# A change to a kernel

A Trainium2 kernel in raw Bass. Each change is traced through the code before it is run; then its result is given, and at the end why.

## The inputs

From the reference program:

~~~python
kernel_name = 'mk_perceiver_d1_seqx_r4_1ae3d5'
~~~

The reference program's inputs, by name, type and shape:

~~~text
x: float32 [2, 64, 256]
ctx_1024: float32 [2, 1024, 256]
L0_xattn_Wq: float32 [256, 1024]
L0_xattn_Wkv: float32 [256, 2048]
L0_xattn_null_key: float32 [64]
L0_xattn_null_value: float32 [64]
L0_xattn_Wout: float32 [1024, 256]
L0_xattn_bout: float32 [256]
L0_attn_Wq: float32 [256, 256]
L0_attn_Wk: float32 [256, 256]
L0_attn_Wv: float32 [256, 512]
L0_attn_Wg: float32 [256, 512]
L0_attn_Wgk1: float32 [256, 16]
L0_attn_Wgk2: float32 [16, 256]
L0_attn_bgk2: float32 [256]
L0_attn_Wo: float32 [512, 256]
L0_attn_g_norm_weight: float32 [128]
L0_ffn_wg: float32 [256, 8]
L0_ffn_fc1_w: float32 [8, 1024, 256]
L0_ffn_fc1_b: float32 [8, 1024]
L0_ffn_fc2_w: float32 [8, 1024, 256]
L0_ffn_fc2_b: float32 [8, 256]
L0_ffn_ln_gamma: float32 [256]
L0_ffn_ln_beta: float32 [256]
~~~

## The kernel

This version passes the check below. Parts that the changes do not touch are left out, as marked.

~~~python
from contextlib import ExitStack
import numpy as np
import concourse.bass as bass
from concourse import mybir
F32 = mybir.dt.float32
F32R = mybir.dt.float32r
U32 = mybir.dt.uint32
ALU = mybir.AluOpType
ACT = mybir.ActivationFunctionType
AX = mybir.AxisListType
P = 128
B, S, D = 2, 64, 256
NK = 1024
# ... lines 14 to 26 stand in the diff
GATE_NORM = 16.0
E, FH = 8, 1024
FC = FH // P
N_TOK = B * S
CAP = 2 * int(1.25 * ((N_TOK + E - 1) // E))
SLOTS = 64
# ... lines 33 to 39 stand in the diff
    t = np.arange(P)
    c[:, C_EYE:C_EYE + P] = np.eye(P)
# ... lines 42 to 49 stand in the diff
        cols = t[right]
        same = block[:, None] == block[None, cols]
        c[:, C_MASK + n * 64:C_MASK + (n + 1) * 64] = same & ~right[:, None]
        u, at = t[:, None], t[None, :]
        in_right = (u >= edge[None, :]) & (u <= at)
# ... lines 55 to 58 left out
def block_kernel(nc, a, out):
    with ExitStack() as whole:
        def sem(name):
            return whole.enter_context(nc.semaphore(name))
        def alloc(stack, name, shape, dt=F32):
            return stack.enter_context(nc.sbuf_tensor(name, shape, dt))
        ps = whole.enter_context(nc.psum_tensor("ps", [P, 8, 512], F32))
        def keep(name, shape, dt=F32):
            return alloc(whole, name, shape, dt)
        const = keep("const", [P, C_WIDTH])
        eye = const[:, C_EYE:C_EYE + P]
# ... lines 70 to 77 stand in the diff
        xn = keep("xn", [P, D])
        xnT = keep("xnT", [P, DC, P])
        bout = keep("bout", [P, D])
        gamma = keep("gamma", [P, D])
        beta = keep("beta", [P, D])
        gnorm = keep("gnorm", [P, LDV])
        stat = keep("stat", [P, 4, 16])
# ... lines 85 to 87 left out
        w_lg = keep("w_lg", [P, DC, LH * LDV])
        w_lo = keep("w_lo", [P, LH, D])
        w_gk1 = keep("w_gk1", [P, DC, LR])
        w_gk2 = keep("w_gk2", [32, LH * LDK])
        w_route = keep("w_route", [P, DC, E])
# ... lines 93 to 127 stand in the diff
        for e in range(E):
            w1.append(keep(f"w1_{e}", [P, DC, FH]))
            w2.append(keep(f"w2_{e}", [P, FC, D]))
        lin = ExitStack()
        lqT = alloc(lin, "lqT", [P, 2, 2, P])
        lkT = alloc(lin, "lkT", [P, 2, P])
        lowT = alloc(lin, "lowT", [32, P])
        gate = alloc(lin, "gate", [P, 4, LH * LDK])
        lv = alloc(lin, "lv", [P, LH * LDV])
# ... lines 137 to 143 stand in the diff
        lstat = alloc(lin, "lstat", [P, 4, LH])
        lin.close()
        moe = whole
        rt = alloc(moe, "rt", [P, 16, 8])
# ... lines 148 to 152 left out
        xd = alloc(moe, "xd", [P, DC, E * SLOTS])
        hid = alloc(moe, "hid", [P, FH])
        hu = alloc(moe, "hu", [P, FC, 2, CAP])
        ht = alloc(moe, "ht", [P, FC, 2, CAP])
        hT = alloc(moe, "hT", [P, 2, FC, 2, SLOTS])
# ... lines 158 to 167 stand in the diff
        ld_small = sem("ld_small")
        ld_exp = [sem(f"ld_exp{e}") for e in range(E)]
        st_out = sem("st_out")
        dve_seq = sem("dve_seq")
        act_seq = sem("act_seq")
        var_ready = sem("var_ready")
        rstd_ready = sem("rstd_ready")
        xn_ready = sem("xn_ready")
# ... lines 176 to 181 stand in the diff
        nk_tanh = sem("nk_tanh")
        null_psum = sem("null_psum")
        null_ready = sem("null_ready")
        wk_high = sem("wk_high")
        wk_ready = sem("wk_ready")
        ctxT_high = sem("ctxT_high")
# ... lines 188 to 193 stand in the diff
        el_ready = sem("el_ready")
# ... lines 195 to 205 stand in the diff
        low_ready = sem("low_ready")
        logit_psum = sem("logit_psum")
        qk_psum = sem("qk_psum")
        qk_ready = sem("qk_ready")
# ... lines 210 to 224 left out
        lr_ready = sem("lr_ready")
# ... lines 226 to 250 left out
        out_ready = sem("out_ready")
        units = [(b, c, g) for b in range(B) for c in range(NC) for g in range(G)]
        NU = len(units)
        STEPS = NU * KT
# ... lines 255 to 260 stand in the diff
            def load_chunk(n):
                b, c = n // NC, n % NC
# ... lines 263 to 286 stand in the diff
            sp.dma_start(gnorm[:], rows("gnorm")).then_inc(ld_small, 16)
            sp.dma_start(b1[:], a["b1"]).then_inc(ld_small, 16)
            for e in range(E):
                half = SLOTS * (e % 2)
                sp.dma_start(b2[half:half + SLOTS, e // 2, :],
                             a["b2"][e:e + 1, :].broadcast_to([SLOTS, D])).then_inc(ld_small, 16)
            sp.dma_start(w_v[:], a["Wkv"][:, INNER:2 * INNER].rearrange("(c p) n -> p c n", p=P)).then_inc(ld_wv, 16)
            sp.dma_start(w_out[:], chunked("Wout")).then_inc(ld_wv, 16)
            load_chunk(2)
            sp.dma_start(w_lq[:], chunked("lWq")).then_inc(ld_lin, 16)
            sp.dma_start(w_lk[:], chunked("lWk")).then_inc(ld_lin, 16)
            sp.dma_start(w_lv[:], chunked("lWv")).then_inc(ld_lin, 16)
            sp.dma_start(w_lg[:], chunked("lWg")).then_inc(ld_lin, 16)
            sp.dma_start(w_lo[:], chunked("lWo")).then_inc(ld_lin, 16)
# ... lines 301 to 315 stand in the diff
                    sp.wait_ge(wo_psum, 1)
                sp.dma_start(w1[e][:], a["fc1T"][e].rearrange("(c p) n -> p c n", p=P)).then_inc(ld_exp[e], 16)
                sp.dma_start(w2[e][:], a["fc2"][e].rearrange("(c p) n -> p c n", p=P)).then_inc(ld_exp[e], 16)
            sp.wait_ge(out_ready, 1)
            sp.dma_start(out, fin[:, 2, :]).then_inc(st_out, 16)
# ... lines 321 to 343 stand in the diff
            def link(ins):
                seq[0] += 1
                ins.then_inc(act_seq, 1)
                act.wait_ge(act_seq, seq[0])
# ... lines 348 to 377 stand in the diff
                if s >= NE:
                    act.wait_ge(esum_ready, s - NE + 1)
                    act.wait_ge(mix_done, s - NE + 1)
                nc.scalar.activation(ex[:, r], ps[:, S_BANK + s % 2], ACT.Exp, scale=DH ** -0.5)
                nc.scalar.activation(ex_h[:, r], ps[:, S_BANK + s % 2], ACT.Exp, scale=DH ** -0.5).then_inc(e_ready, 1)
                if s + KT < STEPS:
# ... lines 384 to 391 stand in the diff
            link(nc.scalar.activation(gate[:, 0], ps[:, 3, 0:D], ACT.Abs))
            link(nc.scalar.activation(gate[:, 1], gate[:, 0], ACT.Exp, scale=-1.0))
            nc.scalar.activation(gate[:, 2], gate[:, 1], ACT.Ln, bias=1.0).then_inc(gln_ready, 1)
# ... lines 395 to 397 left out
            for pair in range(2):
                act.wait_ge(dec_psum, pair + 1)
                bank = (6, 2)[pair]
                src = ps[:, bank:bank + 2, :].rearrange("p a n -> p (a n)")[:, 0:NL * P]
                nc.scalar.activation(decay[:, pair].rearrange("p l t -> p (l t)"), src, ACT.Exp,
                                     scale=1.0 / GATE_NORM).then_inc(dec_ready, 1)
            act.wait_ge(g_psum, 1)
            nc.scalar.activation(silu[:, 0], ps[:, 5], ACT.Tanh, scale=0.5).then_inc(gtanh_ready, 1)
# ... lines 406 to 412 left out
            nc.scalar.activation(rt[:, 2], rt[:, 1], ACT.Exp, accum_out=rt[:, 3, 0:1]).then_inc(rexp_ready, 1)
            act.wait_ge(xd_psum, 2)
            copy(xd[:, 1], ps[:, 5], xd_ready)
            for n in range(E // 2):
# ... lines 417 to 421 left out
                for half in range(2):
# ... lines 423 to 425 left out
                    nc.scalar.activation(ht[:, 4 * half:4 * half + 4], hu[:, 4 * half:4 * half + 4], ACT.Tanh,
                                         scale=0.5).then_inc(ht_ready, 1)
# ... lines 428 to 431 left out
        def _(dve):
            V = nc.vector
            seq = [0]
            def link(ins):
                seq[0] += 1
                ins.then_inc(dve_seq, 1)
                dve.wait_ge(dve_seq, seq[0])
            def norm_stats(n, src):
                link(V.bn_stats(stat[:, n, 0:6], src))
                link(V.bn_aggr(stat[:, n, 6:8], stat[:, n, 0:6]))
                V.tensor_scalar(stat[:, n, 8:9], stat[:, n, 7:8], LN_EPS, None, ALU.add).then_inc(var_ready, 1)
            def normalise(n, dst, src):
                dve.wait_ge(rstd_ready, n + 1)
                return V.tensor_scalar(dst, src, stat[:, n, 6:7], stat[:, n, 9:10], ALU.subtract, ALU.mult)
# ... lines 446 to 495 stand in the diff
                r = s % NE
                dve.wait_ge(e_ready, s + 1)
# ... lines 498 to 537 stand in the diff
            for r in range(2):
                rows = slice(64 * r, 64 * r + 64)
                V.tensor_scalar(lqT[rows, :, r, :], qk[rows, 0], LDK ** -0.5, None, ALU.mult).then_inc(qk_ready, 1)
            V.tensor_copy(lkT[:], qk[:, 1]).then_inc(qk_ready, 1)
# ... lines 542 to 545 left out
            for pair in range(2):
                dve.wait_ge(dec_ready, pair + 1)
                V.tensor_tensor(kx[:, pair], decay[:, pair],
                                lkT[:, pair].unsqueeze(1).broadcast_to([P, NL, P]), ALU.mult).then_inc(kx_ready, 1)
                for n, half in enumerate(LEVELS):
# ... lines 551 to 558 stand in the diff
            for n, half in enumerate(LEVELS):
                dve.wait_ge(lev_psum, 2 + n // 2)
                src = ps[:, (1, 6, 7)[n // 2], 256 * (n % 2):256 * (n % 2) + 256].rearrange("p (h m l) -> p h m l", h=LH, l=half)
                mask = const[:, C_MASK + 64 * n:C_MASK + 64 * n + 64].bitcast(U32).rearrange("p (m l) -> p m l", l=half)
                mask = mask.unsqueeze(1).broadcast_to([P, LH, 64 // half, half])
# ... lines 564 to 572 left out
            V.scalar_tensor_tensor(out=lo[:, 1].rearrange("p (h d) -> p h d", d=LDV),
                                   in0=silu[:, 1].rearrange("p (h d) -> p h d", d=LDV), scalar=0.5,
                                   in1=gnorm[:].unsqueeze(1).broadcast_to([P, LH, LDV]), op0=ALU.mult,
                                   op1=ALU.mult).then_inc(v_ready, 1)
            dve.wait_ge(sq_ready, 1)
            link(V.tensor_reduce(lstat[:, 0], lo[:, 0].rearrange("p (h d) -> p h d", d=LDV), AX.X, ALU.add))
            V.tensor_scalar(lstat[:, 1], lstat[:, 0], 1.0 / LDV, LN_EPS, ALU.mult, ALU.add).then_inc(ms_ready, 1)
            dve.wait_ge(lr_ready, 1)
# ... lines 581 to 584 left out
            V.tensor_tensor(lo[:, 0], lo[:, 2], lo[:, 1], ALU.mult).then_inc(lo_ready, 1)
# ... lines 586 to 589 left out
            V.tensor_tensor(x2[:], x2[:], beta[:], ALU.add).then_inc(x2_ready, 1)
# ... lines 591 to 611 left out
            V.scalar_tensor_tensor(out=onehot[:], in0=slot_no, scalar=slot[1], in1=onehot[:], op0=ALU.is_equal,
                                   op1=ALU.add).then_inc(oh_ready, 1)
# ... lines 614 to 619 left out
            link(V.tensor_scalar(rt[:, 13, 0:2], rt[:, 11, 0:2], rt[:, 12, 2:3], None, ALU.mult))
            dve.wait_ge(xd_psum, 1)
            V.tensor_copy(xd[:, 0], ps[:, 3]).then_inc(xd_ready, 1)
            dve.wait_ge(oh_ready, 1)
            link(V.tensor_scalar(gated[:], slot_no, slot[0], rt[:, 13, 0:1], ALU.is_equal, ALU.mult))
# ... lines 625 to 631 stand in the diff
                    dve.wait_ge(hidT_psum, 2 * n + half + 1)
                    if n >= 1:
                        dve.wait_ge(hT_ready, 2 * (n - 1) + half + 1)
                    bias = b1[:, 2 * n:2 * n + 2, chunks].rearrange("p e c -> p c e").unsqueeze(3)
                    V.tensor_tensor(hu[:, chunks],
                                    ps[:, 6 + half].rearrange("p (c e s) -> p c e s", c=4, e=2)[:, :, :, 0:CAP],
                                    bias.broadcast_to([P, 4, 2, CAP]), ALU.add).then_inc(hu_ready, 1)
                for half in range(2):
# ... lines 640 to 643 left out
                    V.scalar_tensor_tensor(out=hT[:, n % 2, chunks, :, 0:CAP], in0=ht[:, chunks], scalar=1.0,
                                           in1=hu[:, chunks], op0=ALU.add, op1=ALU.mult).then_inc(hT_ready, 1)
            def rows_out(n):
# ... lines 647 to 649 left out
                V.scalar_tensor_tensor(out=ysb[:, n % 2], in0=ps[:, 2, 0:D], scalar=0.5, in1=b2[:, n],
                                       op0=ALU.mult, op1=ALU.add).then_inc(y_ready, 1)
# ... lines 652 to 660 left out
            dve.wait_ge(c_psum, E // 2)
# ... lines 662 to 666 left out
            V.tensor_tensor(fin[:, 2], fin[:, 0], x2[:], ALU.add).then_inc(out_ready, 1)
        @block.tensor
        def _(pe):
            MM = nc.tensor.matmul
# ... lines 671 to 675 left out
            def split_product(dst, lhs, rhs, start, stop):
                parts = [(0, 0), (0, 1), (1, 0)]
                for m, (i, j) in enumerate(parts):
# ... lines 679 to 706 stand in the diff
                b, c, g = units[u]
                n = b * NC + c
                pe.wait_ge(el_ready, s + 1)
                pe.wait_ge(ctx_ready, n + 1)
                if b == 1 and c == 0 and t == 0:
                    pe.wait_ge(mixT_ready, DC * (g + 1))
                for half in range(DC):
                    cols = slice(half * P, (half + 1) * P)
                    last = split_product(ps[:, mix_bank(half, g)], [x[:, n % 2, t, cols] for x in (ctx_h, ctx_l)],
# ... lines 716 to 760 stand in the diff
                for c in range(DC):
                    last = MM(ps[:, 1 + j // 4, (j % 4) * P:(j % 4 + 1) * P], w_q[:, c, j * P:(j + 1) * P],
# ... lines 763 to 770 stand in the diff
                last = MM(ps[0:H, 3, 0:P], null_kt[:, j], qT[:, j], start=j == 0, stop=j == NPAIR - 1)
# ... lines 772 to 801 stand in the diff
            for w, weight in enumerate((w_lq, w_lk)):
                for j in range(2):
                    for c in range(DC):
                        last = MM(ps[:, 1, (2 * w + j) * P:(2 * w + j + 1) * P], weight[:, c, j * P:(j + 1) * P],
# ... lines 806 to 808 left out
            MM(ps[:, 3, 0:LH * LDK], lowT[0:LR + 1], w_gk2[0:LR + 1], start=True, stop=True).then_inc(logit_psum, 1)
# ... lines 810 to 816 left out
            for pair in range(2):
                bank = (6, 2)[pair]
                lhs = gate[:, 3, pair * P:(pair + 1) * P]
                MM(ps[:, bank], lhs, const[:, C_DECAY:C_DECAY + 512], start=True, stop=True)
# ... lines 821 to 837 stand in the diff
            pe.wait_ge(v_ready, 1)
            for h in range(LH):
                last = MM(ps[:, 2, h * LDV:(h + 1) * LDV], att[:, h], lv[:, h * LDV:(h + 1) * LDV], start=True,
# ... lines 841 to 856 left out
            MM(ps[:, 2, 0:2 * E], strict, pick[:].rearrange("p k e -> p (k e)"), start=True, stop=False,
               skip_group_check=True)
            MM(ps[:, 2, E:2 * E], ones, pick[:, 0], start=False, stop=True, skip_group_check=True).then_inc(loc_psum, 1)
            pe.wait_ge(oh_ready, 1)
            for c in range(DC):
                MM(ps[:, (3, 5)[c]], xn[:, c * P:(c + 1) * P], onehot[:], start=True, stop=True).then_inc(xd_psum, 1)
# ... lines 863 to 893 left out
            def combine(n):
# ... lines 895 to 897 left out
                MM(ps[:, 4, 0:D], gatedT[:, n], ysb[:, n % 2], start=n == 0, stop=n == E // 2 - 1).then_inc(c_psum, 1)
# ... lines 899 to 924 left out
def kernel(**inputs):
# ... lines 926 to 935 left out
    null_k = np.zeros((P, NPAIR, H), np.float32)
    null_v = np.zeros((H, INNER), np.float32)
    for h in range(H):
        rows = slice(DH * (h % 2), DH * (h % 2) + DH)
# ... lines 940 to 952 left out
~~~

## The check

Each version is built for the chip and then run in the instruction-level simulator with its race detector on. The run must end, and the outputs must be finite and agree with the reference within bounds. A version can fail by a data race, a semaphore race, a deadlock, NaN or inf, wrong values, a read of memory that it has not written, or a refusal by the build. The simulator fills memory that was never written with NaN and refuses most reads of bytes that still belong to an earlier tile.

## Change 1, to the kernel above

~~~diff
--- before.py
+++ after.py
@@ -14,13 +14,14 @@
 H, DH = 16, 64
 INNER = H * DH
 DC = D // P
-CK = 512
+CK = 256
 NC = NK // CK
 KT = CK // P
 G = 2
 HG = H // G
 PG = HG // 2
 NPAIR = H // 2
+PK = PG // KT
 LH, LDK, LDV, LR = 4, 64, 128, 16
 LEVELS = [32, 16, 8, 4, 2, 1]
 NL = len(LEVELS)
@@ -33,7 +34,7 @@
 LN_EPS = 1e-5
 GATE_EPS = 1.1920929e-07
 assert B * S == P and CAP <= SLOTS
-C_EYE, C_STRICT, C_ONES, C_IOTA8, C_ROWONE, C_MASK, C_DECAY, C_SLOT = 0, 128, 256, 384, 392, 400, 784, 1552
+C_EYE, C_ONES, C_STRICT, C_IOTA8, C_MASK, C_DECAY, C_SLOT = 0, 128, 256, 384, 392, 776, 1544
 C_WIDTH = C_SLOT + E * SLOTS
 def shape_constants():
     c = np.zeros((P, C_WIDTH), np.float32)
@@ -42,8 +43,6 @@
     c[:, C_STRICT:C_STRICT + P] = t[:, None] < t[None, :]
     c[:, C_ONES:C_ONES + P] = 1.0
     c[:, C_IOTA8:C_IOTA8 + E] = np.arange(E)
-    c[:, C_ROWONE] = LN_EPS
-    c[:, C_ROWONE + 1] = -0.5
     for n, half in enumerate(LEVELS):
         block, right = t // (2 * half), t // half % 2 == 1
         edge = block * 2 * half + half
@@ -70,8 +69,8 @@
         strict = const[:, C_STRICT:C_STRICT + P]
         ones = const[:, C_ONES:C_ONES + P]
         iota8 = const[:, C_IOTA8:C_IOTA8 + E]
-        minus_half = const[:, C_ROWONE + 1:C_ROWONE + 2]
         slot_no = const[:, C_SLOT:C_SLOT + E * SLOTS]
+        minus_half = keep("minus_half", [P, LH])
         x0 = keep("x0", [P, D])
         x1 = keep("x1", [P, D])
         x2 = keep("x2", [P, D])
@@ -93,35 +92,38 @@
         b1 = keep("b1", [P, E, FC])
         b2 = keep("b2", [P, E // 2, D])
         attn_a = ExitStack()
+        w_k_stage = alloc(attn_a, "w_k_stage", [P, G, DC, INNER // G])
+        stage_t = alloc(attn_a, "stage_t", [P, 2, DC, CK])
+        stage_n = alloc(attn_a, "stage_n", [P, 2, KT, D])
+        w_k_h = alloc(attn_a, "w_k_h", [P, G, DC, INNER // G], F32R)
+        w_k_l = alloc(attn_a, "w_k_l", [P, G, DC, INNER // G], F32R)
         ctxT_h = alloc(attn_a, "ctxT_h", [P, 2, DC, CK], F32R)
         ctxT_l = alloc(attn_a, "ctxT_l", [P, 2, DC, CK], F32R)
-        w_k_h = alloc(attn_a, "w_k_h", [P, DC, INNER], F32R)
-        w_k_l = alloc(attn_a, "w_k_l", [P, DC, INNER], F32R)
-        stage_t = alloc(attn_a, "stage_t", [P, 2, DC, CK])
-        stage_n = alloc(attn_a, "stage_n", [P, 2, KT, D])
-        keys = alloc(attn_a, "keys", [P, 2 * PG, CK])
+        keys = alloc(attn_a, "keys", [P, 2, PK, CK])
+        keys_h = alloc(attn_a, "keys_h", [P, 2, PG, CK], F32R)
+        keys_l = alloc(attn_a, "keys_l", [P, 2, PG, CK], F32R)
         ctx_h = alloc(attn_a, "ctx_h", [P, 2, KT, D], F32R)
         ctx_l = alloc(attn_a, "ctx_l", [P, 2, KT, D], F32R)
         NE = 4
-        ex = alloc(attn_a, "ex", [P, NE, CK])
-        ex_h = alloc(attn_a, "ex_h", [P, NE, CK], F32R)
-        ex_l = alloc(attn_a, "ex_l", [P, NE, CK], F32R)
-        q_blk = alloc(attn_a, "q_blk", [P, NPAIR, B, P])
+        ex = alloc(attn_a, "ex", [P, NE, 512])
+        ex_h = alloc(attn_a, "ex_h", [P, NE, 512], F32R)
+        ex_l = alloc(attn_a, "ex_l", [P, NE, 512], F32R)
+        q_h = alloc(attn_a, "q_h", [P, NPAIR, B, P], F32R)
+        q_l = alloc(attn_a, "q_l", [P, NPAIR, B, P], F32R)
+        alloc(attn_a, "unused", [P, 1024])
         attn_b = ExitStack()
         w_v = alloc(attn_b, "w_v", [P, DC, INNER])
         w_out = alloc(attn_b, "w_out", [P, FC, D])
         mixT = alloc(attn_b, "mixT", [P, DC, H, B, S])
         ex_sum = alloc(attn_b, "ex_sum", [P, H, B, S])
         w_q = mixT[:, 0].rearrange("p h b s -> p (h b s)").rearrange("p (c n) -> p c n", c=DC)
-        null_v = alloc(attn_b, "null_v", [H, INNER])
+        null_v = alloc(attn_b, "null_v", [P, INNER])
         null_k = alloc(attn_b, "null_k", [P, NPAIR, H])
         null_kt = alloc(attn_b, "null_kt", [P, NPAIR, H])
-        null_ex = alloc(attn_b, "null_ex", [H, P])
+        null_ex = alloc(attn_b, "null_ex", [P, P])
         qT = alloc(attn_b, "qT", [P, NPAIR, P])
-        mixed = alloc(attn_b, "mixed", [P, INNER])
         mixedT = alloc(attn_b, "mixedT", [P, FC, P])
-        den = alloc(attn_b, "den", [P, H])
-        w_k_stage = keys[:, 2 * PG - 4:2 * PG, :].rearrange("p (g c) n -> p g c n", g=G)
+        share = alloc(attn_b, "share", [P, G, PG, P])
         attn_b.close()
         attn_a.close()
         w1, w2 = [], []
@@ -137,7 +139,7 @@
         silu = alloc(lin, "silu", [P, 2, LH * LDV])
         decay = alloc(lin, "decay", [P, 2, NL, P])
         kx = alloc(lin, "kx", [P, 2, NL, P])
-        qx = alloc(lin, "qx", [P, 2, 2, NL, 64])
+        qx = alloc(lin, "qx", [P, 2, NL, 2, 64])
         att = alloc(lin, "att", [P, LH, P])
         lo = alloc(lin, "lo", [P, 3, LH * LDV])
         loT = alloc(lin, "loT", [P, LH, P])
@@ -158,10 +160,15 @@
         ysb = alloc(moe, "ysb", [P, 2, D])
         fin = alloc(moe, "fin", [P, 3, D])
         ld_x = sem("ld_x")
+        ld_eye = sem("ld_eye")
         ld_const = sem("ld_const")
+        null_sums = sem("null_sums")
+        half_ready = sem("half_ready")
+        q_high = sem("q_high")
         ld_wq = sem("ld_wq")
-        ld_wk = [sem(f"ld_wk{g}") for g in range(G)]
+        ld_wk = [[sem(f"ld_wk{g}{d}") for d in range(DC)] for g in range(G)]
         ld_ctx = [sem(f"ld_ctx{n}") for n in range(B * NC)]
+        ld_ctxT = [sem(f"ld_ctxT{n}") for n in range(B * NC)]
         ld_null = sem("ld_null")
         ld_wv = sem("ld_wv")
         ld_lin = sem("ld_lin")
@@ -176,6 +183,7 @@
         xnT_psum = sem("xnT_psum")
         xnT_ready = sem("xnT_ready")
         zero_ready = sem("zero_ready")
+        zero_ql = sem("zero_ql")
         q_psum = sem("q_psum")
         q_tanh = sem("q_tanh")
         q_ready = sem("q_ready")
@@ -188,6 +196,7 @@
         ctxT_ready = sem("ctxT_ready")
         ctx_ready = sem("ctx_ready")
         k_psum = sem("k_psum")
+        k_tanh = sem("k_tanh")
         k_ready = sem("k_ready")
         s_psum = sem("s_psum")
         e_ready = sem("e_ready")
@@ -195,11 +204,10 @@
         esum_ready = sem("esum_ready")
         mix_done = sem("mix_done")
         mixT_ready = sem("mixT_ready")
+        mixT_half = sem("mixT_half")
         den_psum = sem("den_psum")
         o_psum = sem("o_psum")
         o_ready = sem("o_ready")
-        oT_psum = sem("oT_psum")
-        oT_ready = sem("oT_ready")
         wo_psum = sem("wo_psum")
         x1_ready = sem("x1_ready")
         low_psum = sem("low_psum")
@@ -255,6 +263,10 @@
         def mix_bank(half, g):
             return 2 * half + g
         K_BANK, S_BANK = 4, 6
+        def den_bank(g):
+            return (4, 6)[g]
+        def value_bank(g):
+            return (5, 7)[g]
         block = whole.enter_context(nc.Block())
         @block.sync
         def _(sp):
@@ -263,24 +275,29 @@
                 if n >= 2:
                     sp.wait_ge(ctx_ready, n - 1)
                 cols = slice(b * NK + c * CK, b * NK + (c + 1) * CK)
-                sp.dma_start(stage_t[:, n % 2], a["ctxT"][:, cols].rearrange("(c p) n -> p c n", p=P)).then_inc(ld_ctx[n], 16)
-                sp.dma_start(stage_n[:, n % 2], a["ctx"][cols, :].rearrange("(t p) d -> p t d", p=P)).then_inc(ld_ctx[n], 16)
+                sp.dma_start(stage_t[:, n % 2], a["ctxT"][:, cols].rearrange("(c p) n -> p c n", p=P)).then_inc(ld_ctxT[n], 16)
+                if n:
+                    sp.dma_start(stage_n[:, n % 2], a["ctx"][cols, :].rearrange("(t p) d -> p t d", p=P)).then_inc(ld_ctx[n], 16)
             def load_wk(g):
-                sp.dma_start(w_k_stage[:, g],
-                             a["Wkv"][:, g * 512:(g + 1) * 512].rearrange("(c p) n -> p c n", p=P)).then_inc(ld_wk[g], 16)
+                for d in range(DC):
+                    sp.dma_start(w_k_stage[:, g, d],
+                                 a["Wkv"][d * P:(d + 1) * P, g * 512:(g + 1) * 512]).then_inc(ld_wk[g][d], 16)
             def chunked(name, p=P):
                 return a[name].rearrange("(c p) n -> p c n", p=p)
             def rows(name, n=P):
                 return a[name].rearrange("(o d) -> o d", o=1).broadcast_to([n, a[name].shape[0]])
             sp.dma_start(x0[:], a["x"]).then_inc(ld_x, 16)
+            sp.dma_start(const[:, 0:C_STRICT], a["const"][:, 0:C_STRICT]).then_inc(ld_eye, 16)
+            load_chunk(0)
             load_wk(0)
-            sp.dma_start(const[:], a["const"]).then_inc(ld_const, 16)
-            load_chunk(0)
             sp.dma_start(w_q, chunked("Wq")).then_inc(ld_wq, 16)
+            sp.dma_start(null_k[:], a["null_k"]).then_inc(ld_null, 16)
+            sp.dma_start(stage_n[:, 0], a["ctx"][0:CK, :].rearrange("(t p) d -> p t d", p=P)).then_inc(ld_ctx[0], 16)
             load_wk(1)
-            sp.dma_start(null_v[:], a["null_v"]).then_inc(ld_null, 16)
-            sp.dma_start(null_k[:], a["null_k"]).then_inc(ld_null, 16)
             load_chunk(1)
+            sp.wait_ge(zero_ready, 3)
+            sp.dma_start(null_v[0:H], a["null_v"]).then_inc(ld_null, 16)
+            sp.dma_start(const[:, C_STRICT:], a["const"][:, C_STRICT:]).then_inc(ld_const, 16)
             sp.dma_start(bout[:], rows("bout")).then_inc(ld_small, 16)
             sp.dma_start(gamma[:], rows("gamma")).then_inc(ld_small, 16)
             sp.dma_start(beta[:], rows("beta")).then_inc(ld_small, 16)
@@ -301,15 +318,14 @@
             sp.dma_start(w_gk1[:], chunked("Wgk1")).then_inc(ld_lin, 16)
             sp.dma_start(w_gk2[0:LR + 1], a["Wgk2b"]).then_inc(ld_lin, 16)
             sp.dma_start(w_route[:], chunked("wg")).then_inc(ld_lin, 16)
-            load_chunk(3)
+            for n in range(3, B * NC):
+                load_chunk(n)
             for e in range(E):
                 if e == 0:
+                    sp.wait_ge(ctx_ready, B * NC)
+                if e == 1:
                     sp.wait_ge(k_psum, STEPS)
                 if e == 2:
-                    sp.wait_ge(ctx_ready, B * NC)
-                if e == 3:
-                    sp.wait_ge(s_psum, STEPS)
-                if e == 4:
                     sp.wait_ge(mix_done, STEPS)
                     sp.wait_ge(esum_ready, STEPS)
                 if e == 7:
@@ -321,23 +337,33 @@
             sp.wait_ge(st_out, 16)
         @block.gpsimd
         def _(pool):
-            nc.gpsimd.memset(q_blk[:], 0.0).then_inc(zero_ready, 1)
-            pool.wait_ge(ld_const, 16)
+            nc.gpsimd.memset(minus_half[:], -0.5).then_inc(half_ready, 1)
+            pool.wait_ge(half_ready, 1)
             for n in range(3):
                 pool.wait_ge(var_ready, n + 1)
-                nc.gpsimd.tensor_tensor(stat[:, n, 9:10], stat[:, n, 8:9], minus_half, ALU.pow).then_inc(rstd_ready, 1)
+                nc.gpsimd.tensor_tensor(stat[:, n, 9:10], stat[:, n, 8:9], minus_half[:, 0:1], ALU.pow).then_inc(rstd_ready, 1)
                 if n == 0:
+                    nc.gpsimd.memset(q_h[:].bitcast(F32), 0.0).then_inc(zero_ready, 1)
+                    nc.gpsimd.memset(null_ex[:], 0.0).then_inc(zero_ready, 1)
+                    nc.gpsimd.memset(null_v[:], 0.0).then_inc(zero_ready, 1)
+                    nc.gpsimd.memset(ex_sum[:], 0.0).then_inc(zero_ready, 1)
+                    pool.wait_ge(zero_ready, 4)
+                    pool.wait_ge(null_ready, 1)
+                    pool.wait_ge(ld_eye, 16)
+                    nc.gpsimd.tensor_tensor(ex_sum[0:H].rearrange("p h b q -> p h (b q)"),
+                                            null_ex[0:H].unsqueeze(1).broadcast_to([H, H, P]),
+                                            eye[0:H, 0:H].unsqueeze(2).broadcast_to([H, H, P]),
+                                            ALU.mult).then_inc(null_sums, 1)
                     pool.wait_ge(wo_psum, 1)
                     nc.gpsimd.memset(lowT[:], 1.0).then_inc(zero_ready, 1)
                     nc.gpsimd.memset(lqT[:], 0.0).then_inc(zero_ready, 1)
                 if n == 1:
                     pool.wait_ge(ms_ready, 1)
-                    nc.gpsimd.tensor_tensor(lstat[:, 2], lstat[:, 1], minus_half.broadcast_to([P, LH]),
-                                            ALU.pow).then_inc(lr_ready, 1)
+                    nc.gpsimd.tensor_tensor(lstat[:, 2], lstat[:, 1], minus_half[:], ALU.pow).then_inc(lr_ready, 1)
                     pool.wait_ge(lw_psum, 1)
                     nc.gpsimd.memset(hT[:], 0.0).then_inc(zero_ready, 1)
             pool.wait_ge(var_ready, 4)
-            nc.gpsimd.tensor_tensor(stat[:, 3, 9:10], stat[:, 3, 8:9], minus_half, ALU.pow).then_inc(rstd_ready, 1)
+            nc.gpsimd.tensor_tensor(stat[:, 3, 9:10], stat[:, 3, 8:9], minus_half[:, 0:1], ALU.pow).then_inc(rstd_ready, 1)
         @block.scalar
         def _(act):
             seq = [0]
@@ -348,30 +374,40 @@
             def copy(dst, src, done):
                 nc.scalar.activation(dst, src, ACT.Copy).then_inc(done, 1)
             def split_wk(g):
-                act.wait_ge(ld_wk[g], 16)
-                copy(w_k_h[:, :, g * 512:(g + 1) * 512], w_k_stage[:, g], wk_high)
+                for d in range(DC):
+                    act.wait_ge(ld_wk[g][d], 16)
+                    copy(w_k_h[:, g, d], w_k_stage[:, g, d], wk_high)
             def keys_tanh(kp):
-                u = kp // PG
+                u, i = divmod(kp, KT)
                 act.wait_ge(k_psum, kp + 1)
-                if kp == PG:
-                    act.wait_ge(wk_ready, G)
+                if kp >= 2:
+                    act.wait_ge(k_ready, kp - 1)
                 if u >= 2:
                     act.wait_ge(s_psum, KT * (u - 1))
-                nc.scalar.activation(keys[:, kp % (2 * PG)], ps[:, K_BANK + kp % 2], ACT.Tanh).then_inc(k_ready, 1)
+                src = ps[:, K_BANK + kp % 2].rearrange("p (j n) -> p j n", j=PK)
+                nc.scalar.activation(keys[:, kp % 2], src, ACT.Tanh)
+                nc.scalar.activation(keys_h[:, u % 2, PK * i:PK * (i + 1)], src, ACT.Tanh).then_inc(k_tanh, 1)
+            act.wait_ge(ld_ctxT[0], 16)
+            copy(ctxT_h[:, 0], stage_t[:, 0], ctxT_high)
             split_wk(0)
-            act.wait_ge(ld_ctx[0], 32)
-            copy(ctxT_h[:, 0], stage_t[:, 0], ctxT_high)
-            split_wk(1)
-            act.wait_ge(ld_null, 32)
+            act.wait_ge(ld_null, 16)
             nc.scalar.activation(null_kt[:], null_k[:], ACT.Tanh).then_inc(nk_tanh, 1)
+            keys_tanh(0)
             for j in range(2):
                 act.wait_ge(q_psum, j + 1)
-                nc.scalar.activation(qT[:, 4 * j:4 * j + 4], ps[:, 1 + j].rearrange("p (j t) -> p j t", t=P),
-                                     ACT.Tanh).then_inc(q_tanh, 1)
-                for kp in range(2 * j, 2 * j + 2):
-                    keys_tanh(kp)
+                src = ps[:, 1 + j].rearrange("p (j t) -> p j t", t=P)
+                nc.scalar.activation(qT[:, 4 * j:4 * j + 4], src, ACT.Tanh).then_inc(q_tanh, 1)
+                if j == 0:
+                    act.wait_ge(zero_ready, 1)
+                for r in range(2):
+                    rows = slice(64 * r, 64 * r + 64)
+                    nc.scalar.activation(q_h[rows, 4 * j:4 * j + 4, :, S * r:S * r + S],
+                                         src[rows].rearrange("p j (b q) -> p j b q", b=B), ACT.Tanh).then_inc(q_high, 1)
+            split_wk(1)
+            keys_tanh(1)
+            act.wait_ge(zero_ready, 2)
             act.wait_ge(null_psum, 1)
-            nc.scalar.activation(null_ex[:], ps[0:H, 3, 0:P], ACT.Exp, scale=DH ** -0.5).then_inc(null_ready, 1)
+            nc.scalar.activation(null_ex[0:H], ps[0:H, 3, 0:P], ACT.Exp, scale=DH ** -0.5).then_inc(null_ready, 1)
             for s in range(STEPS):
                 act.wait_ge(s_psum, s + 1)
                 r = s % NE
@@ -384,8 +420,9 @@
                     keys_tanh(s + KT)
             act.preload_act_table_set("natural_log_exp_and_others")
             for g in range(G):
-                act.wait_ge(oT_psum, g + 1)
-                copy(mixedT[:, 4 * g:4 * g + 4], ps[:, 0].rearrange("p (c t) -> p c t", t=P), oT_ready)
+                act.wait_ge(mix_done, STEPS - (G - 1 - g) * KT)
+                copy(mixT[:, 1, HG * g:HG * (g + 1), B - 1, :],
+                     ps[:, mix_bank(1, g)].rearrange("p (h q) -> p h q", q=S), mixT_half)
             act.wait_ge(xnT_psum, 2)
             copy(xnT[:], ps[:, 0, 0:DC * P].rearrange("p (c t) -> p c t", c=DC), xnT_ready)
             act.wait_ge(logit_psum, 1)
@@ -446,50 +483,60 @@
             def low_part(dst, full, high):
                 return V.tensor_tensor(dst, full, high.bitcast(F32), ALU.subtract)
             def split_wk(g):
-                dve.wait_ge(wk_high, g + 1)
-                cols = slice(g * 512, (g + 1) * 512)
-                low_part(w_k_l[:, :, cols], w_k_stage[:, g], w_k_h[:, :, cols]).then_inc(wk_ready, 1)
+                for d in range(DC):
+                    dve.wait_ge(wk_high, DC * g + d + 1)
+                    low_part(w_k_l[:, g, d], w_k_stage[:, g, d], w_k_h[:, g, d]).then_inc(wk_ready, 1)
             def split_ctxT(n):
                 r = n % 2
                 if n == 0:
                     dve.wait_ge(ctxT_high, 1)
                 else:
-                    dve.wait_ge(ld_ctx[n], 32)
+                    dve.wait_ge(ld_ctxT[n], 16)
                     if n >= 2:
-                        dve.wait_ge(k_psum, G * PG * (n - 1))
+                        dve.wait_ge(k_psum, G * KT * (n - 1))
                     link(V.tensor_copy(ctxT_h[:, r], stage_t[:, r]))
                 low_part(ctxT_l[:, r], stage_t[:, r], ctxT_h[:, r]).then_inc(ctxT_ready, 1)
             def split_ctx(n):
                 r = n % 2
-                dve.wait_ge(ld_ctx[n], 32)
+                dve.wait_ge(ld_ctx[n], 16)
                 if n >= 2:
                     dve.wait_ge(mix_done, G * KT * (n - 1))
                 link(V.tensor_copy(ctx_h[:, r], stage_n[:, r]))
                 low_part(ctx_l[:, r], stage_n[:, r], ctx_h[:, r]).then_inc(ctx_ready, 1)
-            def evacuate(u):
+            def split_keys(kp):
+                u, i = divmod(kp, KT)
+                dve.wait_ge(k_tanh, kp + 1)
+                if u >= 2:
+                    dve.wait_ge(s_psum, KT * (u - 1))
+                pairs = slice(PK * i, PK * (i + 1))
+                low_part(keys_l[:, u % 2, pairs], keys[:, kp % 2], keys_h[:, u % 2, pairs]).then_inc(k_ready, 1)
+            def evacuate(u, halves=DC):
                 b, c, g = units[u]
                 dve.wait_ge(mix_done, KT * (u + 1))
-                for half in range(DC):
+                for half in range(halves):
                     V.tensor_copy(mixT[:, half, HG * g:HG * (g + 1), b, :],
                                   ps[:, mix_bank(half, g)].rearrange("p (h q) -> p h q", q=S)).then_inc(mixT_ready, 1)
+            V.memset(q_l[:].bitcast(F32), 0.0).then_inc(zero_ql, 1)
             dve.wait_ge(ld_x, 16)
             norm_stats(0, x0[:])
             normalise(0, xn[:], x0[:]).then_inc(xn_ready, 1)
+            split_ctxT(0)
             split_wk(0)
-            split_ctxT(0)
             dve.wait_ge(xnT_psum, 1)
             V.tensor_copy(xnT[:], ps[:, 0, 0:DC * P].rearrange("p (c t) -> p c t", c=DC)).then_inc(xnT_ready, 1)
-            split_wk(1)
+            split_keys(0)
+            dve.wait_ge(zero_ql, 1)
             for j in range(2):
-                dve.wait_ge(q_tanh, j + 1)
-                dve.wait_ge(zero_ready, 1)
                 for r in range(2):
-                    V.tensor_copy(q_blk[64 * r:64 * r + 64, 4 * j:4 * j + 4, :, S * r:S * r + S],
-                                  qT[64 * r:64 * r + 64, 4 * j:4 * j + 4].rearrange("p j (b q) -> p j b q", b=B)
-                                  ).then_inc(q_ready, 1)
+                    rows, cols = slice(64 * r, 64 * r + 64), slice(S * r, S * r + S)
+                    dve.wait_ge(q_high, 2 * j + r + 1)
+                    low_part(q_l[rows, 4 * j:4 * j + 4, :, cols],
+                             qT[rows, 4 * j:4 * j + 4].rearrange("p j (b q) -> p j b q", b=B),
+                             q_h[rows, 4 * j:4 * j + 4, :, cols]).then_inc(q_ready, 1)
+                if j == 0:
+                    split_wk(1)
+            split_keys(1)
             split_ctx(0)
-            dve.wait_ge(ld_small, 16 * (5 + E))
-            V.tensor_tensor(x1[:], x0[:], bout[:], ALU.add).then_inc(x1_ready, 1)
             for s in range(STEPS):
                 u, t = divmod(s, KT)
                 b, c, g = units[u]
@@ -498,40 +545,42 @@
                 if s >= NE:
                     dve.wait_ge(mix_done, s - NE + 1)
                 low_part(ex_l[:, r], ex[:, r], ex_h[:, r]).then_inc(el_ready, 1)
+                if s + KT < STEPS:
+                    split_keys(s + KT)
                 total = ex_sum[:, HG * g:HG * (g + 1), b, :]
                 tile = ex[:, r].rearrange("p (h q) -> p h q", q=S)
-                if c == 0 and t == 0:
-                    V.tensor_copy(total, tile).then_inc(esum_ready, 1)
+                if s == 0:
+                    dve.wait_ge(null_sums, 1)
                 else:
                     dve.wait_ge(esum_ready, s)
-                    V.tensor_tensor(total, total, tile, ALU.add).then_inc(esum_ready, 1)
+                V.tensor_tensor(total, total, tile, ALU.add).then_inc(esum_ready, 1)
                 n = b * NC + c
-                if g == 0 and n + 1 < B * NC:
-                    if t == 1:
+                if t == 0 and n + 1 < B * NC:
+                    if g == 0:
                         split_ctxT(n + 1)
-                if g == 1 and n + 1 < B * NC and t == 2:
-                    split_ctx(n + 1)
-                if t == 2 and u >= 1 and units[u - 1][1] == NC - 1:
-                    evacuate(u - 1)
+                    else:
+                        split_ctx(n + 1)
+                if t == 0 and u >= 2 and units[u - 2][1] == NC - 1:
+                    evacuate(u - 2)
             def finish_group(g):
                 dve.wait_ge(den_psum, g + 1)
-                cols = slice(HG * g, HG * (g + 1))
-                bank = (5, 6)[g]
-                link(V.reciprocal(den[:, cols], ps[:, bank, 0:HG]))
+                link(V.reciprocal(share[:, g], ps[:, den_bank(g)].rearrange("p (j t) -> p j t", t=P)))
                 dve.wait_ge(o_psum, g + 1)
-                V.tensor_tensor(mixed[:, 512 * g:512 * (g + 1)].rearrange("p (h d) -> p h d", d=DH),
-                                ps[:, K_BANK + g].rearrange("p (h d) -> p h d", d=DH),
-                                den[:, cols].unsqueeze(2).broadcast_to([P, HG, DH]), ALU.mult).then_inc(o_ready, 1)
+                V.tensor_tensor(mixedT[:, PG * g:PG * (g + 1)], ps[:, value_bank(g)].rearrange("p (j t) -> p j t", t=P),
+                                share[:, g], ALU.mult).then_inc(o_ready, 1)
+            evacuate(NU - 2, 1)
             finish_group(0)
-            evacuate(NU - 1)
+            evacuate(NU - 1, 1)
+            dve.wait_ge(ld_small, 16 * (5 + E))
+            V.tensor_tensor(x1[:], x0[:], bout[:], ALU.add).then_inc(x1_ready, 1)
             finish_group(1)
             dve.wait_ge(wo_psum, 1)
             dve.wait_ge(x1_ready, 1)
-            link(V.tensor_tensor(x1[:], x1[:], ps[:, 1, 0:D], ALU.add))
+            link(V.tensor_tensor(x1[:], x1[:], ps[:, 2, 0:D], ALU.add))
             norm_stats(1, x1[:])
             normalise(1, xn[:], x1[:]).then_inc(xn_ready, 1)
             dve.wait_ge(low_psum, 1)
-            dve.wait_ge(zero_ready, 3)
+            dve.wait_ge(zero_ready, 6)
             V.tensor_copy(lowT[0:LR], ps[0:LR, 2, 0:P]).then_inc(low_ready, 1)
             dve.wait_ge(qk_psum, 1)
             qk = ps[:, 1].rearrange("p (w j t) -> p w j t", w=2, j=2)
@@ -551,8 +600,9 @@
                     right = lqT[:, pair].rearrange("p r (m w l) -> p r m w l", w=2, l=half)[:, :, :, 1, :]
                     dec = decay[:, pair, n].rearrange("p (m w l) -> p m w l", w=2, l=half)[:, :, 1, :]
                     dec = dec.unsqueeze(1).broadcast_to([P, 2, 64 // half, half])
-                    V.tensor_tensor(qx[:, pair, :, n].rearrange("p r (m l) -> p r m l", l=half), right, dec,
+                    V.tensor_tensor(qx[:, pair, n].rearrange("p r (m l) -> p r m l", l=half), right, dec,
                                     ALU.mult).then_inc(qx_ready, 1)
+            dve.wait_ge(ld_const, 16)
             dve.wait_ge(lev_psum, 1)
             link(V.tensor_tensor(att[:], ps[:, 0].rearrange("p (h t) -> p h t", t=P),
                                  eye.unsqueeze(1).broadcast_to([P, LH, P]), ALU.mult))
@@ -625,7 +675,7 @@
             dve.wait_ge(xd_psum, 2)
             link(V.tensor_scalar(onehot[:], slot_no, slot[1], rt[:, 13, 1:2], ALU.is_equal, ALU.mult))
             V.tensor_tensor(gated[:], gated[:], onehot[:], ALU.add).then_inc(gated_ready, 1)
-            dve.wait_ge(zero_ready, 4)
+            dve.wait_ge(zero_ready, 7)
             def bias_and_silu(n):
                 for half in range(2):
                     chunks = slice(4 * half, 4 * half + 4)
@@ -679,28 +729,30 @@
                     last = MM(dst, lhs[i], rhs[j], start=start and m == 0, stop=stop and m == len(parts) - 1)
                 return last
             def project_keys(kp):
-                u, j = divmod(kp, PG)
+                u, i = divmod(kp, KT)
                 b, c, g = units[u]
                 n = b * NC + c
                 pe.wait_ge(ctxT_ready, n + 1)
-                pe.wait_ge(wk_ready, g + 1)
+                pe.wait_ge(wk_ready, DC * (g + 1))
                 if kp >= 2:
-                    pe.wait_ge(k_ready, kp - 1)
-                cols = slice((g * PG + j) * P, (g * PG + j + 1) * P)
-                for d in range(DC):
-                    last = split_product(ps[:, K_BANK + kp % 2], [w[:, d, cols] for w in (w_k_h, w_k_l)],
-                                         [x[:, n % 2, d, :] for x in (ctxT_h, ctxT_l)], d == 0, d == DC - 1)
+                    pe.wait_ge(k_tanh, kp - 1)
+                for j in range(PK):
+                    cols = slice((PK * i + j) * P, (PK * i + j + 1) * P)
+                    for d in range(DC):
+                        last = split_product(ps[:, K_BANK + kp % 2, j * CK:(j + 1) * CK],
+                                             [w[:, g, d, cols] for w in (w_k_h, w_k_l)],
+                                             [x[:, n % 2, d, :] for x in (ctxT_h, ctxT_l)], d == 0, d == DC - 1)
                 last.then_inc(k_psum, 1)
             def scores(s):
                 u, t = divmod(s, KT)
                 b, c, g = units[u]
-                pe.wait_ge(k_ready, PG * (u + 1))
+                pe.wait_ge(k_ready, KT * (u + 1))
                 if s >= 2:
                     pe.wait_ge(e_ready, s - 1)
                 for j in range(PG):
-                    last = MM(ps[:, S_BANK + s % 2, j * P:(j + 1) * P],
-                              keys[:, PG * (u % 2) + j, t * P:(t + 1) * P], q_blk[:, g * PG + j, b, :],
-                              start=True, stop=True)
+                    last = split_product(ps[:, S_BANK + s % 2, j * P:(j + 1) * P],
+                                         [k[:, u % 2, j, t * P:(t + 1) * P] for k in (keys_h, keys_l)],
+                                         [q[:, g * PG + j, b, :] for q in (q_h, q_l)], True, True)
                 last.then_inc(s_psum, 1)
             def weighted_sum(s):
                 u, t = divmod(s, KT)
@@ -716,45 +768,40 @@
                                          [x[:, s % NE, :] for x in (ex_h, ex_l)], c == 0 and t == 0,
                                          c == NC - 1 and t == KT - 1)
                 last.then_inc(mix_done, 1)
-            def denominators(g, bank):
+            def denominators(g):
                 pe.wait_ge(esum_ready, STEPS - (G - 1 - g) * KT)
-                heads = range(HG * g, HG * (g + 1))
-                MM(ps[:, bank, 0:HG], null_ex[:], eye[0:H, HG * g:HG * (g + 1)], start=True, stop=False,
-                   skip_group_check=True)
-                for n, h in enumerate(heads):
-                    last = MM(ps[:, bank, n:n + 1], ex_sum[:, h].rearrange("p b q -> p (b q)"), ones[:, 0:1],
-                              start=False, stop=n == HG - 1, skip_group_check=True)
+                for j in range(PG):
+                    for r in range(2):
+                        h = HG * g + 2 * j + r
+                        last = MM(ps[64 * r:64 * r + 64, den_bank(g), j * P:(j + 1) * P], ones[:, 0:DH],
+                                  ex_sum[:, h].rearrange("p b q -> p (b q)"), start=True, stop=True)
                 last.then_inc(den_psum, 1)
             def null_values(g):
-                MM(ps[:, K_BANK + g], null_ex[:], null_v[:, 512 * g:512 * (g + 1)], start=True, stop=False,
-                   skip_group_check=True)
+                for j in range(PG):
+                    MM(ps[:, value_bank(g), j * P:(j + 1) * P], null_v[:, (PG * g + j) * P:(PG * g + j + 1) * P],
+                       null_ex[:], start=j == 0, stop=False, skip_group_check=True)
             def values(g):
-                pe.wait_ge(mixT_ready, DC * (G + g + 1))
+                pe.wait_ge(mixT_ready, 2 * DC + g + 1)
+                pe.wait_ge(mixT_half, g + 1)
                 pe.wait_ge(ld_wv, 32)
-                for n, h in enumerate(range(HG * g, HG * (g + 1))):
+                for j in range(PG):
                     for half in range(DC):
-                        last = MM(ps[:, K_BANK + g, n * DH:(n + 1) * DH],
-                                  mixT[:, half, h].rearrange("p b q -> p (b q)"), w_v[:, half, h * DH:(h + 1) * DH],
-                                  start=False, stop=n == HG - 1 and half == DC - 1, skip_group_check=True)
+                        for r in range(2):
+                            h = HG * g + 2 * j + r
+                            last = MM(ps[64 * r:64 * r + 64, value_bank(g), j * P:(j + 1) * P],
+                                      w_v[:, half, h * DH:(h + 1) * DH],
+                                      mixT[:, half, h].rearrange("p b q -> p (b q)"), start=False,
+                                      stop=j == PG - 1 and half == DC - 1, skip_group_check=True)
                 last.then_inc(o_psum, 1)
-            def transpose_mixed(g):
+            def output(g):
                 pe.wait_ge(o_ready, g + 1)
-                if g:
-                    pe.wait_ge(oT_ready, g)
-                for n in range(4):
-                    last = nc.tensor.transpose(ps[:, 0, n * P:(n + 1) * P],
-                                               mixed[:, 512 * g + n * P:512 * g + (n + 1) * P], eye)
-                last.then_inc(oT_psum, 1)
-            def output(g):
-                pe.wait_ge(oT_ready, g + 1)
                 for n in range(4 * g, 4 * g + 4):
-                    last = MM(ps[:, 1, 0:D], mixedT[:, n], w_out[:, n], start=n == 0, stop=n == FC - 1)
+                    last = MM(ps[:, 2, 0:D], mixedT[:, n], w_out[:, n], start=n == 0, stop=n == FC - 1)
                 if g == G - 1:
                     last.then_inc(wo_psum, 1)
-            pe.wait_ge(ld_const, 16)
+            pe.wait_ge(ld_eye, 16)
             transpose_xn(0)
             project_keys(0)
-            project_keys(1)
             pe.wait_ge(xnT_ready, 1)
             pe.wait_ge(ld_wq, 16)
             for j in range(NPAIR):
@@ -763,8 +810,7 @@
                               xnT[:, c], start=c == 0, stop=c == DC - 1)
                 if j % 4 == 3:
                     last.then_inc(q_psum, 1)
-            project_keys(2)
-            project_keys(3)
+            project_keys(1)
             pe.wait_ge(q_tanh, 2)
             pe.wait_ge(nk_tanh, 1)
             for j in range(NPAIR):
@@ -772,30 +818,31 @@
             last.then_inc(null_psum, 1)
             pe.wait_ge(q_ready, 4)
             LAG = 2
-            for s in range(STEPS + LAG):
+            for s in range(STEPS):
                 if s == LAG:
                     pe.wait_ge(null_ready, 1)
-                if s < STEPS:
-                    scores(s)
-                    if s + KT < STEPS:
-                        project_keys(s + KT)
+                scores(s)
+                if s + KT < STEPS:
+                    project_keys(s + KT)
                 if s >= LAG:
                     weighted_sum(s - LAG)
             pe.wait_ge(k_ready, STEPS)
-            denominators(0, 5)
+            denominators(0)
+            pe.wait_ge(ld_null, 32)
             null_values(0)
+            weighted_sum(STEPS - 2)
             values(0)
-            transpose_mixed(0)
-            pe.wait_ge(o_ready, 1)
-            denominators(1, 6)
+            weighted_sum(STEPS - 1)
+            pe.wait_ge(e_ready, STEPS)
+            denominators(1)
             null_values(1)
+            output(0)
             values(1)
-            output(0)
-            transpose_mixed(1)
             output(1)
             transpose_xn(1)
             pe.wait_ge(xnT_ready, 2)
             pe.wait_ge(ld_lin, 16 * 8)
+            pe.wait_ge(ld_const, 16)
             for c in range(DC):
                 last = MM(ps[0:LR, 2, 0:P], w_gk1[:, c], xnT[:, c], start=c == 0, stop=c == DC - 1)
             last.then_inc(low_psum, 1)
@@ -821,17 +868,17 @@
                 MM(ps[:, bank + 1, 0:NL * P - 512], lhs, const[:, C_DECAY + 512:C_DECAY + NL * P], start=True,
                    stop=True).then_inc(dec_psum, 1)
             pe.wait_ge(qk_ready, 3)
-            for h in range(LH):
-                last = MM(ps[:, 0, h * P:(h + 1) * P], lkT[:, h // 2], lqT[:, h // 2, h % 2], start=True, stop=True)
+            for pair in range(2):
+                last = MM(ps[:, 0, 2 * pair * P:2 * (pair + 1) * P], lkT[:, pair], lqT[:, pair], start=True, stop=True)
             last.then_inc(lev_psum, 1)
             pe.wait_ge(kx_ready, 2)
             pe.wait_ge(dec_ready, 2)
             for n in range(NL):
                 pe.wait_ge(qx_ready, NL + n + 1)
-                for h in range(LH):
-                    at = 256 * (n % 2) + 64 * h
-                    last = MM(ps[:, (1, 6, 7)[n // 2], at:at + 64], kx[:, h // 2, n], qx[:, h // 2, h % 2, n],
-                              start=True, stop=True)
+                for pair in range(2):
+                    at = 256 * (n % 2) + 128 * pair
+                    last = MM(ps[:, (1, 6, 7)[n // 2], at:at + 128], kx[:, pair, n], qx[:, pair, n], start=True,
+                              stop=True)
                 if n % 2:
                     last.then_inc(lev_psum, 1)
             pe.wait_ge(att_ready, 1)
~~~

### Trace

1. Hunks in order.
- Constants: CK 512→256, so NC=4, KT=2, PK=2. The column offsets of const change, and the minus-half column becomes a [P,4] tile `minus_half`.
- SBUF: `w_k_stage` gets its own tile; `keys_h`, `keys_l`, `q_h`, `q_l`, `share` and `unused` are new; `mixed`, `den` and `q_blk` go; `qx` is re-ordered.
- Semaphores: new `ld_eye`, `ld_ctxT`, `ld_wk[g][d]`, `k_tanh`, `q_high`, `zero_ql`, `null_sums`, `half_ready`, `mixT_half`; `oT_*` go.
- SP: loads re-ordered; null_v now loads after `zero_ready`; expert waits move.
- Pool: more memsets, and a null term put into `ex_sum`.
- ACT and DVE: key and query splitting, half of the last evacuation on ACT, transposed normalising.
- PE: split scores, denominators and values written transposed, output in bank 2, pair-wide lin matmuls.

2. Space. Kept tiles: const 2056·4=8224, minus_half 16, and 30912 of others if the hidden lines hold w_lq, w_lk and w_lv (8192): 39152. attn_a: seven tiles of 8192 (57344), eight of 4096 (32768), ex 24576: 114688. attn_b: w_v, w_out and ex_sum 24576, mixT 16384, null_v 4096, three null tiles 1536, qT, mixedT and share 12288: 58880. Sum 212720, against about 208 KiB. The old sums were 39168, 114688 and 58944, or 212800, so the new total is 80 bytes smaller whatever the hidden lines hold. It fits.

3. Expert overlays, 16384 bytes each. Expert 0 covers w_k_stage, stage_t and stage_n; SP waits `ctx_ready` ≥ 8, which follows split_ctx(7), the last reader on DVE. Expert 1 covers w_k_h and w_k_l; `k_psum` ≥ STEPS, with NU=16 and STEPS=32, and project_keys runs for kp 0..31. Expert 2 starts at ctxT_h and waits for `mix_done` and `esum_ready` 32, after every score and key split. Expert 7 begins exactly at attn_b, guarded by `wo_psum`. The `unused` tile keeps that alignment.

4. Start-up deadlock? PE needs ctxT_ready 1 and wk_ready 2 for project_keys(0); DVE gives them after ACT's ctxT_high and wk_high 1,2. DVE's split_wk(1) at j=0 waits wk_high 4, which ACT gives after both q banks; those need only q_psum 2. null_psum needs q_tanh 2 and nk_tanh 1. null_ready then lets Pool give null_sums, which DVE needs at s=0. No cycle.

5. Main loop. s=0: scores(0) needs k_ready 2; project_keys(2) needs k_tanh 1. ACT's keys_tanh(2) needs k_psum 3 and k_ready 1; DVE then runs split_keys(2). s=2: k_ready 4 comes from kp 3, projected at s=1. kp=4 reuses keys_h slot 0 after s_psum ≥ 2, so scores(0) and (1) are done. Middle, s=16: split_ctxT(5) waits k_psum 16, met; evacuate(6) waits mix_done 14, given in PE's trip 15. weighted_sum(16), in trip 18, waits mixT_ready 2. evacuate(7) at s=18 waits mix_done 16, and weighted_sum(18) waits mixT_ready 4. Last: PE leaves the loop with mix_done 30.

6. Tail. denominators(0) waits esum_ready 30, the end of u=14. evacuate(14,1) makes mixT_ready 5; values(0) wants 2·2+0+1=5 and mixT_half 1, which ACT gives at mix_done 30. weighted_sum(31) follows; evacuate(15,1) gives 6, values(1) wants 6. Bank 2 is rewritten by output(0) only after ACT's copy, through mixT_half. Banks 6 and 7 wait for e_ready 32; banks 4 and 5 for k_ready 32. This order holds.

7. Is the value accumulation right under the written-bits? null_values starts with start=True at j=0 over all four quadrants of the bank, then start=False over clear bits, which overwrites. The values matmuls then add to disjoint columns and quadrants. The Trainium skill's PSUM page allows one first flag per bank and quadrant. No other start enters banks 5 or 7 meanwhile.

8. Denominator values. `ex_sum` is zeroed, then partitions 0..15 get null_ex[p,q]·eye[p,h], so ones times ex_sum gives the null term once per head. eye and ones lie in columns 0..255, loaded under ld_eye before use. null_ex partitions 16..127 and null_v 16..127 are memset before the 16-row writes (zero_ready 2, zero_ready 3).

9. zero_ready counts: q_h 1, null_ex 2, null_v 3, ex_sum 4, lowT 5, lqT 6, hT 7. DVE waits 6 and 7. All come from Pool in order. q_l has its own `zero_ql`.

10. DMA semaphores. ld_wk is one per DMA, and ld_ctx and ld_ctxT one per chunk and kind. ld_null is not: SP issues `sp.dma_start(null_k[:], a["null_k"]).then_inc(ld_null, 16)` and later `sp.dma_start(null_v[0:H], a["null_v"]).then_inc(ld_null, 16)`. ACT now has `act.wait_ge(ld_null, 16)` where it had 32. Can null_v's increments meet that 16? Between the two issues SP runs stage_n, wk1, load_chunk(1) (n=1, no wait) and `sp.wait_ge(zero_ready, 3)`. zero_ready 3 comes from Pool, after var_ready 1, from DVE's norm_stats, from ld_x. Nothing there waits on null_k's completion or on ACT's wait.

11. Does one queue order them? Both issue from SP. The Trainium skill's DMA page says completion is not FIFO per issuing engine, and that two DMAs in flight on one semaphore can fill each other's count, so a wait can pass before the first has landed. null_k is a 128-partition load over 16 engines; null_v has 16 rows. The count 16 may therefore mix both, and ACT's tanh may read null_k early. The PE wait of 32 is a full total and sound.

12. Lin changes: lqT[:,pair] is [P,2,128], N=256; qx[:,pair,n] is [P,2,64], N=128, into the same columns as before. DVE's low_part for q has both SBUF inputs on the same rows. Nothing found.

13. Weighing: dependencies, banks and counts trace clean. One wait is loose: ACT's 16 on ld_null, which two unordered DMAs raise. The same bytes are also a possible data race, but the semaphore ambiguity is met first, at the wait itself. In ordinary timing null_k would land first, so values would be right; a detector that goes by order should object. The forecast is a semaphore race, with the remaining doubt on whether the detector treats the two SP loads as ordered.

Verdict before the run: it fails with a semaphore race (chance of passing: 35 in 100).

### Result

The version failed with a semaphore race.

~~~text
SemaphoreRace: Activation (I-168) waits for semaphore $127 ld_null >= 16, which can be met by SP (I-58) (incremented it to 16) and also by SP (I-65) (incremented it to 32): on hardware the wait may pass after either.
~~~

## Trying a fix

Steps 10, 11 and 13 found it: I-168 is ACT's `act.wait_ge(ld_null, 16)`, I-58 the null_k load, I-65 the null_v load. The repair tried here keeps null_v out of that count. Its own semaphore does so without delaying either load; no other printed load semaphore has a partial wait.

~~~diff
--- before.py
+++ after.py
@@ -171,4 +171,5 @@
         ld_ctxT = [sem(f"ld_ctxT{n}") for n in range(B * NC)]
         ld_null = sem("ld_null")
+        ld_null_v = sem("ld_null_v")
         ld_wv = sem("ld_wv")
         ld_lin = sem("ld_lin")
@@ -297,5 +298,5 @@
             load_chunk(1)
             sp.wait_ge(zero_ready, 3)
-            sp.dma_start(null_v[0:H], a["null_v"]).then_inc(ld_null, 16)
+            sp.dma_start(null_v[0:H], a["null_v"]).then_inc(ld_null_v, 16)
             sp.dma_start(const[:, C_STRICT:], a["const"][:, C_STRICT:]).then_inc(ld_const, 16)
             sp.dma_start(bout[:], rows("bout")).then_inc(ld_small, 16)
@@ -829,5 +830,5 @@
             pe.wait_ge(k_ready, STEPS)
             denominators(0)
-            pe.wait_ge(ld_null, 32)
+            pe.wait_ge(ld_null_v, 16)
             null_values(0)
             weighted_sum(STEPS - 2)
~~~

Each semaphore now has one load and one wait for its full 16. PE still gets null_k in order through `nk_tanh`, and null_v through the new wait, which also follows Pool's memset by way of `zero_ready` 3. The new risks are one more semaphore and a left-out use of `ld_null`, both unlikely to hurt. The larger doubt is a second fault in the long change that this message hid; the counts and banks recounted show none. Chance of passing: 83 in 100.

The patched version passed the check.

The run confirms that the separated counts clear the message and that no fault hidden behind it shows in the check; the patched version was not run on a chip. The patch cures the fault. It adds no order: null_v is still issued at the same place, its overlap with the null_k load stays, and no part of the change is given up.

## Why change 1 failed

The rule is in the message and on the Trainium skill's DMA page: when two DMAs in flight share a semaphore, a wait for less than their full total does not show that the first has landed. The later load's increments would be harmless only if ordered after ACT's wait or after the null_k load's increments. Before the change, ACT waited for 32, the full total. On a chip, ACT could read a `null_k` not fully landed (not run).

The trace in hindsight. The forecast was right. Steps 10 and 11 decided it. The doubt left in step 13, whether the detector takes two SP loads as ordered, is settled: it does not.

Step 4 is false in "those need only q_psum 2": at j=0 ACT also runs `act.wait_ge(zero_ready, 1)` before it writes `q_h`. Pool gives that count after var_ready 1, so there is still no cycle.

Step 2's 39152 for the kept tiles rests partly on left-out lines, as it says.

To carry over. When a change lowers a wait on a semaphore that several DMAs raise, from the full total to a part of it, check that every increment that the wait does not count is ordered after the wait, or after the increments that it counts; SP's issue order does not settle it.
